# A change to a kernel

A Trainium2 kernel in raw Bass for eight cores. Each change is traced through the code before it is run; then its result is given, and at the end why.

## The inputs

From the reference program:

~~~python
kernel_name = 'mk_flamingo_gated_d1_seqx_r8_214b67'
~~~

The reference program's inputs, by name, type and shape, before any split over the cores:

~~~text
x: float32 [32, 64, 256]
ctx_2048: float32 [32, 64, 256]
g_xattn: float32 [1]
g_ffn: float32 [1]
L0_xattn_Wq: float32 [512, 64]
L0_xattn_Wkv: float32 [1024, 64]
L0_xattn_Wout: float32 [64, 512]
L0_xattn_bout: float32 [64]
L0_ffn_gate_w: float32 [8, 256]
L0_ffn_w1: float32 [8, 128, 256]
L0_ffn_w2: float32 [8, 256, 128]
L0_ffn_w3: float32 [8, 128, 256]
L0_ffn_ws1: float32 [128, 256]
L0_ffn_ws2: float32 [256, 128]
L0_ffn_ws3: float32 [128, 256]
~~~

## The kernel

This version passes the check below. Parts that the changes do not touch are left out, as marked.

~~~python
from contextlib import ExitStack
import numpy as np
import concourse.bass as bass
from concourse import mybir
F32 = mybir.dt.float32
F32R = mybir.dt.float32r
ALU = mybir.AluOpType
ACT = mybir.ActivationFunctionType
AX = mybir.AxisListType
CORES = 8
P = 128
B_ALL, C, N = 32, 64, 256
B = B_ALL // CORES
HEADS, DH = 8, 64
E_ROUTED, INTER = 8, 128
EXPERTS = E_ROUTED + 1
D = N
PAIRS = B // 2
TOK = B * C
JB = N // P
DB = D // P
EPS = 1e-5
LAG = 2
SECONDS_AFTER = {4: [0], 5: [1], 6: [2, 3], 7: [4], 8: [5, 6], 9: [7], 10: [8]}
SPLIT_AFTER = {4: [2], 5: [3, 4], 6: [5], 7: [6]}
ADDED_AFTER = {3: [0], 4: [1], 5: [2], 6: [3], 7: [4], 8: [5, 6]}
LATE = EXPERTS - 2
EARLY = 4
BUSY = {"start": 18, "products": 3, "keys": 2, "tokens": 1}
G_BUFS = LAG + 1
SPLIT_IN = {1: [0], 2: [1], 3: [2], 4: [3], 5: [4, 5], 6: [6], 7: []}
LOW_IN = {1: [], 2: [0, 1], 3: [], 4: [2, 3], 5: [4, 5], 6: [], 7: [6]}
AT_ONCE = 1
W_COLS = 2 * DB * INTER + D
UC = C + 1
K_ID, K_EARLIER = 0, P
K_GATE = K_EARLIER + E_ROUTED ** 2
K_BO = K_GATE + 2
K_ROUTE = K_BO + 1
K_COLS = K_ROUTE + DB * E_ROUTED
HALF = HEADS // 2
HALVES, DUOS = 2 * B, 4 * B
LAST = B - 1
TURNS = range(1, HALVES)
STEP = C // 2
MAX_ROWS = C + STEP + 1
COLS = 64
GROUPS = [(0, 1, 2), (3, 4, 5), (6, 7)]
LAST_GROUPS = [(0, 1), (2, 3), (4,), (5,), (6,), (7,)]
NG = len(GROUPS)
LAST_BANKS = NG * LAST + len(LAST_GROUPS) - 2
RING_PAIRS = 3
def uses_in(n):
    scores, maxima, keys = -n % RING_PAIRS, (1 - n) % RING_PAIRS, (2 - n) % RING_PAIRS
    other = [("V", (n + 1) // 2, keys)] if n % 2 else [("Y", 0, keys)] if n == HALVES - 2 else []
    if n == 1:
        uses = [("S", 2 * n + 3, maxima), ("G", n + 2, keys), ("P", 2 * n + 1, scores), ("S", 2 * n + 4, maxima), *other, ("M", n + 1, scores)]
    elif n == HALVES - 1:
        uses = [("P", 2 * n, scores), ("X", 0, maxima), ("P", 2 * n + 1, scores)]
    else:
        uses = [("P", 2 * n, scores), ("G", n + 2, keys), ("S", 2 * n + 3, maxima), ("M", n + 1, maxima if n == HALVES - 2 else scores if other else keys)]
        uses += [*other, ("S", 2 * n + 4, maxima), ("P", 2 * n + 1, scores)]
    many = {"P": DUOS, "S": 2 * HALVES, "G": HALVES, "V": B, "M": HALVES, "Y": 1, "X": 1}
    return [((use, i), pair) for use, i, pair in uses if i < many[use] and (use, i) not in HEAD]
HEAD = {("G", 0): 0, ("S", 0): 1, ("S", 1): 2, ("G", 1): 0, ("P", 0): 1, ("M", 0): 2, ("S", 2): 0, ("P", 1): 1, ("S", 3): 2,
        ("G", 2): 0, ("M", 1): 1, ("S", 4): 1, ("P", 2): 2}
PAIRS_USED = [*HEAD.items()] + [use for n in TURNS for use in uses_in(n)]
RING, PAIR_OF = [[used[k] for used in PAIRS_USED] for k in range(2)]
RING_AT = {use: n for n, use in enumerate(RING)}
EARLIER = [max((m for m in range(n) if PAIR_OF[m] == PAIR_OF[n]), default=None) for n in range(len(RING))]
def groups_of(b):
    return GROUPS if b < LAST else LAST_GROUPS
def group_of(b, h):
    grp = [h in heads for heads in groups_of(b)].index(True)
    return groups_of(b)[grp], NG * b + grp
def normed(m):
    return m + 1 if m < NG * LAST else NG * LAST + LAST_GROUPS[m - NG * LAST][-1] + 1
def shape_constants():
    k = np.zeros((P, K_GATE), np.float32)
    k[:, K_ID:K_ID + P] = np.eye(P)
    k[:, K_EARLIER:K_GATE] = np.tri(E_ROUTED, k=-1).reshape(-1)
    return k
def need(eng, sem, value):
    if value > 0:
        eng.wait_ge(sem, value)
def build(nc, wqk, wvo, small, xc, xres, w_all, out):
    with ExitStack() as stack:
        def sb(name, shape, dt=F32):
            return stack.enter_context(nc.sbuf_tensor(name, shape, dt))
        def sem(name):
            return stack.enter_context(nc.semaphore(name))
# ... lines 92 to 101 left out
        nl = sb("nl", [P, HEADS, C], F32R)
        tg = sb("tg", [P, 2])
        tgb = sb("tgb", [P, 1])
        warm = sb("warm", [P, 1])
# ... lines 106 to 118 left out
        xl = [sb(f"xl{b}", [P, N], F32R) for b in range(B)]
        ch = [None] + [sb(f"ch{b}", [P, N], F32R) for b in range(1, B)]
        cl = [None] + [sb(f"cl{b}", [P, N], F32R) for b in range(1, B)]
        kh = [sb(f"kh{q}", [P, 2, N], F32R) for q in range(3)]
        kl = [sb(f"kl{q}", [P, 2, N], F32R) for q in range(3)]
# ... lines 124 to 157 left out
        ring_banks = stack.enter_context(nc.psum_tensor("ring_banks", [P, RING_PAIRS, 2, 512], F32))
        pa_banks = stack.enter_context(nc.psum_tensor("pa_banks", [P, 2, 512], F32))
        pa = [pa_banks[:, t, :] for t in range(2)]
        phu = [ring_banks[:, 2, 0, :], ring_banks[:, 2, 1, :], ring_banks[:, 0, 1, :], ring_banks[:, 1, 1, :]]
        def gate_of(e):
            return phu[e % len(phu)][:, 0:TOK]
        def up_of(e):
            return phu[(e + (e == EXPERTS - 1)) % len(phu)][:, TOK:2 * TOK]
        def hidden_of(e):
            return {LATE: phu[3][:, 0:TOK], EXPERTS - 1: phu[0][:, TOK:2 * TOK]}[e] if e >= LATE else g[e % G_BUFS][:, :]
        def by_tokens(e):
            return phu[e].rearrange("p (t m i) -> p t m i", t=PAIRS, i=INTER)
        def by_pairs(t):
            return t.rearrange("p (t i) -> p t i", t=PAIRS)
        def gate_and_up(e):
            return [by_tokens(e)[:, :, m, :] for m in range(2)] if e < EARLY else [by_pairs(gate_of(e)), by_pairs(up_of(e))]
        py = [pa, [ring_banks[:, q, 0, :] for q in range(2)]]
        def result_of(e, t):
            return (phu[2 + t] if e == LATE else py[t][min(e, LATE) % 2])[:, 0:D]
        mprod = ring_banks[:, 2, :, 0:HEADS // 4 * C].rearrange("p i (k c) -> p i k c", c=C)
        nprod = pa_banks[:, :, 0:HEADS // 2 * C].rearrange("p o (k c) -> p o k c", c=C)
        wvo_in, small_in, x0_in, c0_in, xc1_in, xc_in, xr_in = (sem(f"{n}_in") for n in ("wvo", "small", "x0", "c0", "xc1", "xc", "xr"))
        wqk_in = [sem(f"wqk_in{i}") for i in range(2)]
# ... lines 181 to 184 left out
        mz_done = sem("mz_done")
        tanh_done = sem("tanh_done")
        tg_done = sem("tg_done")
        mprod_done = sem("mprod_done")
# ... lines 189 to 192 left out
        nf_done = sem("nf_done")
        first_values = sem("first_values")
        nh_done = sem("nh_done")
        nl_done = sem("nl_done")
# ... lines 197 to 206 left out
        ring_filled = sem("ring_filled")
        kh_done = sem("kh_done")
        kl_done = sem("kl_done")
        u_done = sem("u_done")
        max_done = sem("max_done")
        mi_done = sem("mi_done")
        first_maxima = sem("first_maxima")
        first_in = sem("first_in")
        exp_done = sem("exp_done")
        av_filled = sem("av_filled")
        rz_done = sem("rz_done")
# ... lines 218 to 259 left out
        def rows_of(g):
            return slice(C * g, C * g + C)
        def ring_of(use, i):
            return ring_banks[:, PAIR_OF[RING_AT[use, i]], :, :]
        def filled(eng, use, i):
            eng.wait_ge(ring_filled, RING_AT[use, i] + 1)
        def turned_rows(t):
            return ring_banks[:, 0, 1, 0:D].rearrange("p (d i) -> p d i", i=P) if t < PAIRS - 1 else pa_banks[:, 0:DB, 0:P]
        def by_duos(t):
            return t[:, :, :].rearrange("r (i p g) c -> r p i (g c)", p=2, g=2)
        def by_halves(t):
            return t.rearrange("r p (i g) c -> r p i (g c)", g=2)
        def w1_of(w, m, db):
            return w[:, (m * DB + db) * INTER:(m * DB + db + 1) * INTER]
        def w13_of(w, db):
            return w[:, 0:2 * DB * INTER].rearrange("p (m d i) -> p d m i", m=2, i=INTER)[:, db, :, :]
        def split_of(e):
            return (glo_early, e + 1) if e < EARLY else (glo_done, e - EARLY + 1) if e < LATE else (glo_late, e - LATE + 1)
        def w2_of(w):
            return w[:, 2 * DB * INTER:]
        def sums_bank(m):
            return ring_banks[:, m - LAST_BANKS, 0, :] if m >= LAST_BANKS else pa[m % 2]
        def group_units(t, heads):
            return t[:, 0:len(heads) * JB * UC].rearrange("p (k c) -> p k c", c=UC)
        def sums_of(t):
            return pa[1][:, N:2 * N] if t == PAIRS - 1 else ring_of("Y", t)[:, 0, 0:N]
        def logits_of(t):
            return ring_banks[:, 1, 0, E_ROUTED * t:E_ROUTED * (t + 1)]
        first_rows = ring_banks[0:MAX_ROWS, 0, :, N:N + JB * C]
        ZEROS = 3 + 2
        SEL = 1 + 4
# ... lines 291 to 312 left out
        def _(pe):
            def keep_busy(times, banks):
                for _ in range(times):
                    pe.matmul(banks[0:1, 0, 0:N], zeros[:, :], zeros[:, :].broadcast_to([P, N]), start=True, stop=True)
            def key_projections(i):
                pe.wait_ge(wqk_in[i], 16)
                for k in range(2 * i, 2 * i + 2):
                    for odd in range(2):
                        rows = rows_of(odd)
                        mm = pe.matmul(mprod[rows, i, k - 2 * i, :], wqk_s[rows, k, 0:C], wqk_s[rows, k, C:2 * C], start=True, stop=True)
                mm.then_inc(mprod_done, 1)
            def value_projections():
                pe.wait_ge(wvo_in, 16)
                for k in range(HEADS // 2):
                    for to in range(2):
                        for odd in range(2):
                            rows = rows_of(odd)
                            mm = pe.matmul(nprod[rows_of(to), odd, k, :], wvo_s[rows, k, 0:C], wvo_s[rows, k, C:2 * C], start=True, stop=True)
                mm.then_inc(nprod_done, 1)
            order = iter(RING)
            def ring(use, i):
                if (use, i) not in RING_AT:
                    return
                assert next(order) == (use, i)
                turn = RING_AT[use, i]
                if EARLIER[turn] is not None:
                    last, j = RING[EARLIER[turn]]
                    pe.wait_ge(*{"P": (exp_done, j + 1), "S": (max_done, j + 1), "G": (kl_done, j + 1), "V": (u_done, j + 1),
                                 "M": (mi_done, j + 1), "Y": (res_done, j + 1), "X": (xt_done, j + 1)}[last])
                product = {"P": duo_scores, "S": hi_scores, "G": keys, "V": values, "M": max_rows, "Y": turn_sums, "X": turn_tokens}[use]
                product(ring_of(use, i), i).then_inc(ring_filled, 1)
            def keys(banks, m):
                b, i = divmod(m, 2)
                if m == 0:
                    keep_busy(BUSY["products"], banks)
                if b == 0:
                    pe.wait_ge(mf_done, i + 1)
                    pe.wait_ge(c0_in, 16)
                    for p in range(2):
                        rows = rows_of(p)
                        heads = mf[rows, 2 * i:2 * i + 2, :].rearrange("r k c -> r (k c)")
                        mm = pe.matmul(banks[:, p, 0:N], heads, xc_s[rows, 0, 1, :], start=True, stop=True)
                    return mm
                pe.wait_ge(ml_done, 1)
                pe.wait_ge(ch_done, b)
                for step, (w, moving) in enumerate(((mh, ch), (ml, ch), (mh, cl))):
                    if step == 2:
                        pe.wait_ge(cl_done, b)
                    for p in range(2):
                        rows = rows_of(p)
                        heads = w[rows, 2 * i:2 * i + 2, :].rearrange("r k c -> r (k c)")
                        mm = pe.matmul(banks[:, p, 0:N], heads, moving[b][rows, :], start=(step == 0), stop=(step == 2))
                return mm
            def values(banks, b):
                pe.wait_ge(nh_done, 1)
                pe.wait_ge(cl_done, b)
                for step, (rows_t, w) in enumerate(((ch, nh), (cl, nh), (ch, nl))):
                    if step == 2:
                        pe.wait_ge(nl_done, 1)
                    for jb in range(JB):
                        rows = rows_of(jb)
                        mm = pe.matmul(banks[:, jb, :], rows_t[b][rows, P * jb:P * jb + P], w[rows, :, :].rearrange("r h c -> r (h c)"),
                                       start=(step == 0), stop=(step == 2))
                return mm
            def values_at_once():
                pe.wait_ge(nf_done, 1)
                for jb in range(JB):
                    rows = rows_of(jb)
                    mm = pe.matmul(pa[jb], xc_s[rows, 0, 1, P * jb:P * jb + P], nf[rows, :, :].rearrange("r h c -> r (h c)"), start=True, stop=True)
                mm.then_inc(first_values, 1)
            def hi_scores(banks, s):
                m, p = divmod(s, 2)
                b = m // 2
                if s == 0:
                    keep_busy(BUSY["keys"], banks)
                pe.wait_ge(kh_done, m + 1)
                pe.wait_ge(xh_done, b + 1)
                if s == 1:
                    pe.wait_ge(mf_done, 2)
                for ib in range(JB):
                    for g in range(2):
                        rows = rows_of(g)
                        mm = pe.matmul(banks[:, g, N * ib:N * ib + N], xh[b][rows, P * ib:P * ib + P], kh[m % 3][rows, p, :],
                                       start=(ib == 0), stop=(ib == JB - 1))
                return mm
            def turned_maxima(out, of):
                for ib in range(JB):
                    for s in range(2):
                        rows = rows_of(s)
                        mm = pe.matmul(out[:, s, C * ib:C * ib + C], of[rows, ib, 0:MAX_ROWS], ident_r[rows, C * s:C * s + C], start=True, stop=True)
                return mm
            def max_rows(banks, m):
                pe.wait_ge(max_done, 2 * (m + 1))
                return turned_maxima(banks[0:MAX_ROWS, :, 0:JB * C], nmax[m % 2])
            def first_max_rows():
                pe.wait_ge(max_done, 1)
                pe.wait_ge(kh_done, 2)
                pe.wait_ge(consts_done, 1)
                pe.wait_ge(zero_done, ZEROS)
                turned_maxima(first_rows, nmax_first).then_inc(first_maxima, 1)
            def duo_products(banks, d):
                m, p = divmod(d, 2)
                b = m // 2
                pe.wait_ge(kl_done, m + 1)
                pe.wait_ge(xl_done, b + 1)
                for step, (w, moving) in enumerate(((kh, xh), (kl, xh), (kh, xl))):
                    for jb in range(JB):
                        for g in range(2):
                            rows = rows_of(g)
                            pe.matmul(banks[:, g, N * jb:N * jb + N], w[m % 3][rows, p, P * jb:P * jb + P], moving[b][rows, :],
                                      start=(step == 0 and jb == 0), stop=False)
            def duo_scores(banks, d):
                m, p = divmod(d, 2)
                if d not in (0, 2):
                    duo_products(banks, d)
                if d == 0:
                    pe.wait_ge(sel_done, SEL)
                    pe.wait_ge(first_in, 1)
                else:
                    pe.wait_ge(mi_done, m + 1)
                rows_in = mx_first if d == 0 else mx[m % 2]
                for g in range(2):
                    rows = rows_of(g)
                    mm = pe.matmul(banks[:, g, :].rearrange("j (b i) -> j b i", i=N), sel[rows, p, :],
                                   rows_in[rows, :].unsqueeze(1).broadcast_to([C, JB, N]), start=False, stop=True)
                return mm
            def weighted(d):
                if not 0 <= d < DUOS:
                    return
                b, k = divmod(d, 4)
                pe.wait_ge(exp_done, d + 1)
                if k == 0:
                    pe.wait_ge(u_done, b + 1)
                for g in range(2):
                    h = 2 * k + g
                    heads, m = group_of(b, h)
                    if h == heads[0] and 2 <= m < LAST_BANKS:
                        pe.wait_ge(norm_done, normed(m - 2))
                    units = group_units(sums_bank(m), heads)
                    for ib in range(JB):
                        for jb in range(JB):
                            for q in range(0, P, COLS):
                                mm = pe.matmul(units[q:q + COLS, JB * heads.index(h) + ib, :], ex[d % 4][:, g, jb, P * ib + q:P * ib + q + COLS], u[b % 2][:, jb, h, :],
                                               start=(jb == 0), stop=(jb == JB - 1))
                    mm.then_inc(av_filled, 1)
            def turn_sums(banks, t):
                for p in range(2):
                    pe.wait_ge(acc_done[p], t + 1)
                for ib in range(JB):
                    mm = pe.transpose(sums_of(t)[:, P * ib:P * ib + P], acc[t][:, ib, :, :].rearrange("p b c -> p (b c)"), kst[:, K_ID:K_ID + P])
                return mm
            def residual_tokens(t):
                pe.wait_ge(xr_done, 1)
                pe.wait_ge(norm_done, normed(LAST_BANKS - 2))
                pe.matmul(sums_of(t), kst[:, K_ID:K_ID + P], xr[:, t, :], start=True, stop=False)
            def add_sums(t):
                pe.wait_ge(acc_done[0], t + 1)
                pe.wait_ge(norm_done, NG * LAST + HEADS)
                for ib in range(JB):
                    mm = pe.matmul(sums_of(t)[:, P * ib:P * ib + P], acc[t][:, ib, :, :].rearrange("p b c -> p (b c)"), kst[:, K_ID:K_ID + P],
                                   start=False, stop=(ib == JB - 1))
                return mm
            def turn_tokens(banks, t):
                for db in range(DB):
                    pe.wait_ge(tn_done, DB * t + db + 1)
                    mm = pe.transpose(turned_rows(t)[:, db, :], tn[:, t, P * db:P * db + P], kst[:, K_ID:K_ID + P])
                    if db < DB - 1:
                        mm.then_inc(turn_filled, 1)
                return mm
            def route(t):
                pe.wait_ge(xt_done, t + 1)
                for db in range(DB):
                    gate_t = kst[:, K_ROUTE + E_ROUTED * db:K_ROUTE + E_ROUTED * (db + 1)]
                    mm = pe.matmul(logits_of(t), xt[:, db, P * t:P * t + P], gate_t, start=(db == 0), stop=(db == DB - 1))
                return mm
            def hidden_by_tokens(e, t):
                cols, products = slice(P * t, P * t + P), by_tokens(e)[:, t, :, :]
                pe.wait_ge(wl_done, e + 1)
                if e == 2 and t < PAIRS - 1:
                    pe.wait_ge(xt_done, 1)
                for db in range(DB):
# ... lines 494 to 500 left out
            def turn_hidden(e):
                pe.wait_ge(g_done, e + 1)
                for t in range(PAIRS):
                    mm = pe.transpose(phu[e][:, P * t:P * t + P], g[e % G_BUFS][:, P * t:P * t + P], kst[:, K_ID:K_ID + P])
                mm.then_inc(hidden_turned, 1)
            def first(e):
                pe.wait_ge(wl_done, e + 1)
                if e - len(phu) in range(EARLY):
                    pe.wait_ge(glo_early, e - len(phu) + 1)
                else:
                    need(pe, g_done, e - len(phu) + 1 + (e == EXPERTS - 1))
                for m, bank_ in enumerate((gate_of(e), up_of(e))):
# ... lines 513 to 515 left out
                    for db in range(DB):
                        mm = pe.matmul(bank_, w1_of(w_hi[e], m, db), xtl[:, db, :], start=False, stop=(db == DB - 1))
                    if e == EXPERTS - 1 and m == 0:
                        mm.then_inc(gate_filled, 1)
                mm.then_inc(hu_filled, 1)
            pe.wait_ge(nothing_done, 1)
            keep_busy(BUSY["start"], ring_of("G", 0))
            key_projections(0)
            ring("G", 0)
            key_projections(1)
            ring("S", 0)
            ring("S", 1)
            ring("G", 1)
            value_projections()
            first_max_rows()
            pe.wait_ge(max_done, 1)
            duo_products(ring_of("P", 0), 0)
            ring("P", 0)
            values_at_once()
            ring("M", 0)
            ring("S", 2)
            ring("P", 1)
            ring("S", 3)
            ring("G", 2)
            weighted(0)
            ring("M", 1)
            pe.wait_ge(max_done, 4)
            duo_products(ring_of("P", 2), 2)
            ring("S", 4)
            ring("P", 2)
            for n in TURNS:
                if n > 1:
                    ring("P", 2 * n)
                if n == 1:
                    ring("S", 2 * n + 3)
                    weighted(1)
                    ring("G", n + 2)
                    ring("P", 2 * n + 1)
                    ring("S", 2 * n + 4)
                    ring("V", 1)
                    weighted(2)
                    ring("M", n + 1)
                    continue
                ring("G", n + 2)
                ring("S", 2 * n + 3)
                weighted(2 * n - 1)
                if n < HALVES - 1:
                    weighted(2 * n)
                ring("M", n + 1)
                if n % 2:
                    ring("V", (n + 1) // 2)
                if n == HALVES - 2:
                    ring("Y", 0)
                if n == HALVES - 1:
                    ring("X", 0)
                ring("S", 2 * n + 4)
                ring("P", 2 * n + 1)
            weighted(DUOS - 2)
            weighted(DUOS - 1)
            residual_tokens(PAIRS - 1)
            hidden_by_tokens(0, 0)
            add_sums(PAIRS - 1).then_inc(ring_filled, 1)
            for e in range(1, EARLY - 1):
                hidden_by_tokens(e, 0)
            route(0)
            keep_busy(BUSY["tokens"], pa_banks)
            turn_tokens(None, PAIRS - 1).then_inc(ring_filled, 1)
            hidden_by_tokens(EARLY - 1, 0)
            def second(e):
                pe.wait_ge(*split_of(e))
                if e == 0:
                    pe.wait_ge(lg_done, 1)
                for t in range(PAIRS):
                    if e != LATE:
                        need(pe, (y2_done[0], ys_done)[t], min(e, LATE) - 1)
                    rows, y = slice(P * t, P * t + P), result_of(e, t)
                    pe.matmul(y, gh[e % G_BUFS][:, rows], w2_of(w_hi[e]), start=True, stop=False)
                    pe.matmul(y, gh[e % G_BUFS][:, rows], w2_of(w_lo[e]), start=False, stop=False)
                    mm = pe.matmul(y, gl[e % G_BUFS][:, rows], w2_of(w_hi[e]), start=False, stop=True)
                    mm.then_inc(y2_filled[t], 1)
            for e in range(EARLY):
# ... lines 597 to 604 left out
                for done in SECONDS_AFTER[e]:
                    second(done)
                if e - LAG < EARLY:
                    turn_hidden(e - LAG)
        @block.scalar
        def _(act):
            def context_high(b):
                act.wait_ge(*((xc1_in, 16) if b == 1 else (xc_in, 16)))
                act.activation(ch[b][:, :], xc_s[:, b, 1, :], ACT.Copy).then_inc(ch_done, 1)
            def key_weights(i):
                act.wait_ge(mprod_done, i + 1)
                act.activation(mf[:, 2 * i:2 * i + 2, :], mprod[:, i, :, :], ACT.Copy).then_inc(mf_done, 1)
            def value_weights():
                act.wait_ge(nprod_done, 1)
                act.activation(by_duos(nf), by_halves(nprod), ACT.Copy).then_inc(nf_done, 1)
            def keys_high(m):
                if not 0 <= m < HALVES:
                    return
                filled(act, "G", m)
                act.activation(kh[m % 3][:, :, :], ring_of("G", m)[:, :, 0:N], ACT.Copy).then_inc(kh_done, 1)
            def max_in(m):
                if not 0 <= m < HALVES:
                    return
                filled(act, "M", m)
                if m < 2:
                    act.wait_ge(mz_done, m + 2)
                act.activation(mx[m % 2][0:MAX_ROWS, :].rearrange("r (b s i) -> r b s i", s=2, i=C),
                               ring_of("M", m)[0:MAX_ROWS, :, 0:JB * C].rearrange("r s (b i) -> r b s i", i=C), ACT.Copy).then_inc(mi_done, 1)
            def first_max_in():
                act.wait_ge(first_maxima, 1)
                act.wait_ge(mz_done, 1)
                act.activation(mx_first[0:MAX_ROWS, :].rearrange("r (b s i) -> r b s i", s=2, i=C),
                               first_rows.rearrange("r s (b i) -> r b s i", i=C), ACT.Copy).then_inc(first_in, 1)
            def expo(d):
                if not 0 <= d < DUOS:
                    return
                filled(act, "P", d)
                need(act, av_filled, 2 * (d - 4) + 2)
                act.activation(ex[d % 4][:, :, :, :].rearrange("j g b i -> j g (b i)"), ring_of("P", d), ACT.Exp).then_inc(exp_done, 1)
            def values_out(b):
                if b >= B:
                    return
                if b == 0:
                    act.wait_ge(first_values, 1)
                else:
                    filled(act, "V", b)
                need(act, av_filled, HEADS * (b - 1))
                act.wait_ge(tanh_done, 1)
                act.activation(u[b % 2][:, :, :, 0:C], (pa_banks[:, :, :] if b == 0 else ring_of("V", b)).rearrange("p b (h c) -> p b h c", c=C), ACT.Copy, scale=tg[:, 0:1]).then_inc(u_done, 1)
            def weights_high(e):
                act.wait_ge(w_in[e], 16)
                act.activation(w_hi[e][:, :], w_raw[e][:, :], ACT.Copy).then_inc(wh_done, 1)
            def turned_high(t):
                if t < PAIRS - 1:
                    filled(act, "X", t)
                    act.activation(xth[:, :, P * t:P * t + P], turned_rows(t), ACT.Copy).then_inc(xth_done, DB)
                    return
                for db in range(DB):
                    act.wait_ge(*((turn_filled, (DB - 1) * t + db + 1) if db < DB - 1 else (ring_filled, len(RING) + 2)))
                    act.activation(xth[:, db, P * t:P * t + P], turned_rows(t)[:, db, :], ACT.Copy).then_inc(xth_done, 1)
            def turned(t):
                act.wait_ge(xtl_done, DB * (t + 1))
                act.activation(xt[:, :, P * t:P * t + P], turned_rows(t), ACT.Copy).then_inc(xt_done, 1)
            act.dma_start(xc_s[:, 0, 0, :], xc[:, 0, 0, :]).then_inc(x0_in, 16)
            act.dma_start(xc_s[:, 0, 1, :], xc[:, 0, 1, :]).then_inc(c0_in, 16)
            key_weights(0)
            keys_high(0)
            key_weights(1)
            act.wait_ge(mf_done, 2)
            act.activation(mh[:, :, :], mf[:, :, :], ACT.Copy).then_inc(mh_done, 1)
            keys_high(1)
            value_weights()
            first_max_in()
            act.wait_ge(small_in, 16)
            act.activation(tg[:, :], kst[:, K_GATE:K_GATE + 2], ACT.Tanh).then_inc(tanh_done, 1)
            expo(0)
            max_in(0)
            context_high(1)
            values_out(0)
            expo(1)
            keys_high(2)
            max_in(1)
            act.wait_ge(nf_done, 1)
            act.activation(nh[:, :, :], nf[:, :, :], ACT.Copy).then_inc(nh_done, 1)
            for n in TURNS:
                expo(2 * n)
                keys_high(n + 2)
                if n % 2 and (n + 3) // 2 < B:
                    context_high((n + 3) // 2)
                if n == 1:
                    expo(2 * n + 1)
                    values_out(1)
                    max_in(n + 1)
                    weights_high(0)
                    continue
                for e in SPLIT_IN[n]:
                    weights_high(e)
                max_in(n + 1)
                if n % 2:
                    values_out((n + 1) // 2)
                if n == HALVES - 1:
                    turned_high(0)
                expo(2 * n + 1)
            turned(0)
            for e in range(HALVES - 1, EXPERTS):
                weights_high(e)
            act.activation(warm[:, :], tg[:, 0:1], ACT.Silu).then_inc(table_done, 1)
            act.wait_ge(bnt_done, PAIRS)
            act.activation(x1[:, PAIRS - 1, :], sums_of(PAIRS - 1), ACT.Copy).then_inc(res_done, 1)
            turned_high(PAIRS - 1)
            turned(PAIRS - 1)
            def silu(e):
                act.wait_ge(*((hu_filled, e + 1) if e < EXPERTS - 1 else (gate_filled, 1)))
                need(act, g_done, e - 1)
                act.activation(by_pairs(hs[e % 2][:, :]), gate_and_up(e)[0], ACT.Silu).then_inc(silu_done, 1)
            def hidden_high(e):
                act.wait_ge(*((hidden_turned, e + 1) if e < EARLY else (g_done, e + 1)))
                need(act, y2_filled[1], e - G_BUFS + 1)
                act.activation(gh[e % G_BUFS][:, :], phu[e][:, 0:TOK] if e < EARLY else hidden_of(e), ACT.Copy).then_inc(ghi_done, 1)
            def result_out(e):
                act.wait_ge(y2_filled[1], e + 1)
                act.wait_ge(comb_done, 1)
                need(act, y2_done[1], e - 1)
                act.activation(ys[e % 2][:, :], result_of(e, 1), ACT.Copy, scale=comb[:, 1, e:e + 1]).then_inc(ys_done, 1)
            for e in range(EARLY):
                silu(e)
# ... lines 731 to 745 left out
        def _(dve):
# ... lines 747 to 750 left out
            def stats(b):
                dve.wait_ge(*((x0_in, 16) if b == 0 else (xc1_in, 16) if b == 1 else (xc_in, 16)))
                dve.bn_stats(bn6[:, b, :], xc_s[:, b, 0, :]).then_inc(bn_done, 1)
            def aggregate(b):
                dve.wait_ge(bn_done, b + 1)
                dve.bn_aggr(mv[:, b, :], bn6[:, b, :]).then_inc(stats_done, 1)
            def norm_high(b):
                dve.wait_ge(rstd_done, min(b + 1, 3))
                dve.tensor_scalar(xh[b][:, :], xc_s[:, b, 0, :], mv[:, b, 0:1], rstd[:, b:b + 1], ALU.subtract, ALU.mult).then_inc(xh_done, 1)
            def norm_full(b):
                dve.tensor_scalar(xn[b][:, :], xc_s[:, b, 0, :], mv[:, b, 0:1], rstd[:, b:b + 1], ALU.subtract, ALU.mult).then_inc(xn_done, 1)
            def keys_low(m):
                if not 0 <= m < HALVES:
                    return
                if m == 1:
                    dve.wait_ge(first_in, 1)
                dve.wait_ge(kh_done, m + 1)
                dve.tensor_tensor(kl[m % 3][:, :, :], ring_of("G", m)[:, :, 0:N], kh[m % 3][:, :, :].bitcast(F32), ALU.subtract).then_inc(kl_done, 1)
            def maxima(s):
                if not 0 <= s < 2 * HALVES:
                    return
                m, p = divmod(s, 2)
                filled(dve, "S", s)
                to = nmax_first if s == 0 else nmax[m % 2]
                columns = to[:, :, :].rearrange("i b (g p c) -> i g b p c", p=2, c=STEP)[:, :, :, p, 0]
                dve.tensor_reduce(columns, ring_of("S", s).rearrange("i g (b j) -> i g b j", j=N), AX.X, ALU.max, negate=True).then_inc(max_done, 1)
            def denominators(b, grp):
                heads, m = groups_of(b)[grp], NG * b + grp
                dve.wait_ge(av_filled, HEADS * b + heads[-1] + 1)
                at = JB * heads[0]
                dve.reciprocal(rz[:, b, at:at + JB * len(heads)], group_units(sums_bank(m), heads)[:, :, C]).then_inc(rz_done, 1)
            def divide(b, grp):
                heads, m = GROUPS[grp], NG * b + grp
                dve.wait_ge(rz_done, m + 1)
                need(dve, acc_done[b % 2], b // 2)
                units, at = JB * len(heads), JB * heads[0]
                dve.tensor_tensor(o[b % 2].rearrange("p h b c -> p (h b) c")[:, at:at + units, :], group_units(sums_bank(m), heads)[:, :, 0:C],
                                  rz[:, b, at:at + units].unsqueeze(2).broadcast_to([P, units, C]), ALU.mult).then_inc(norm_done, 1)
            def divide_and_add(grp):
                heads, m = groups_of(LAST)[grp], NG * LAST + grp
                dve.wait_ge(rz_done, m + 1)
                for h in heads:
                    need(dve, norm_done, NG * LAST + h if h > 0 else 0)
                    for ib in range(JB):
                        unit, at = JB * heads.index(h) + ib, JB * h + ib
                        total, part, rest = acc[LAST // 2][:, ib, LAST % 2, :], group_units(sums_bank(m), heads)[:, unit, 0:C], rz[:, LAST, at:at + 1]
                        if h == 0:
                            ins = dve.tensor_scalar(total, part, rest, None, ALU.mult)
                        else:
                            ins = dve.scalar_tensor_tensor(out=total, in0=part, scalar=rest, in1=total, op0=ALU.mult, op1=ALU.add)
                    ins.then_inc(norm_done, 1)
            def normalized(d):
                if not 0 <= d < DUOS:
                    return
                b, k = divmod(d, 4)
                if b < LAST:
                    if k > 0:
                        denominators(b, k - 1)
                        divide(b, k - 1)
                else:
                    for grp, heads in enumerate(LAST_GROUPS):
                        if heads[-1] // 2 == k:
                            denominators(b, grp)
                            divide_and_add(grp)
            def residual(t):
                filled(dve, "Y", t)
                dve.wait_ge(xr_done, 1)
                dve.tensor_tensor(x1[:, t, :], sums_of(t), xr[:, t, :], ALU.add).then_inc(res_done, 1)
            def token_stats(t):
                if t < PAIRS - 1:
                    dve.wait_ge(res_done, t + 1)
                else:
                    dve.wait_ge(ring_filled, len(RING) + 1)
                dve.bn_stats(bn6t[:, t, :], x1[:, t, :] if t < PAIRS - 1 else sums_of(t)).then_inc(bnt_done, 1)
                dve.wait_ge(bnt_done, t + 1)
                dve.bn_aggr(mvt[:, t, :], bn6t[:, t, :]).then_inc(statt_done, 1)
            def token_norm(t):
                dve.wait_ge(res_done, t + 1)
                dve.wait_ge(rstdt_done, t + 1)
                for db in range(DB):
                    cols = slice(P * db, P * db + P)
                    dve.tensor_scalar(tn[:, t, cols], x1[:, t, cols], mvt[:, t, 0:1], rstdt[:, t:t + 1], ALU.subtract, ALU.mult).then_inc(tn_done, 1)
            def turned_low(t):
                cols = slice(P * t, P * t + P)
                if t < PAIRS - 1:
                    dve.wait_ge(xth_done, DB * (t + 1))
                    dve.tensor_tensor(xtl[:, :, cols], turned_rows(t), xth[:, :, cols].bitcast(F32), ALU.subtract).then_inc(xtl_done, DB)
                    return
                for db in range(DB):
                    dve.wait_ge(xth_done, DB * t + db + 1)
                    dve.tensor_tensor(xtl[:, db, cols], turned_rows(t)[:, db, :], xth[:, db, cols].bitcast(F32), ALU.subtract).then_inc(xtl_done, 1)
            def logits_out():
                dve.wait_ge(ring_filled, len(RING) + 3)
                dve.tensor_copy(logit[:, :, :].rearrange("p t e -> p (t e)"), ring_banks[:, 1, 0, 0:PAIRS * E_ROUTED]).then_inc(lg_done, 1)
# ... lines 845 to 848 left out
            keys_low(0)
            maxima(0)
            maxima(1)
            keys_low(1)
            stats(1)
            aggregate(1)
            maxima(2)
            maxima(3)
            norm_high(1)
            keys_low(2)
            maxima(4)
            for n in TURNS:
# ... lines 861 to 888 left out
                if n == 4:
                    dve.wait_ge(tanh_done, 1)
                    dve.tensor_tensor(tgb[:, :], tg[:, 0:1], kst[:, K_BO:K_BO + 1], ALU.mult).then_inc(tg_done, 1)
                    dve.tensor_copy(comb[:, :, 0], tg[:, 1:2].broadcast_to([P, PAIRS])).then_inc(tg_done, 1)
            normalized(DUOS - 2)
            normalized(DUOS - 1)
# ... lines 895 to 897 left out
            def hidden_up(e):
                dve.wait_ge(silu_done, e + 1)
                if e == EXPERTS - 1:
                    dve.wait_ge(hu_filled, e + 1)
                if e >= G_BUFS:
                    dve.wait_ge(*split_of(e - G_BUFS))
                dve.tensor_tensor(by_pairs(hidden_of(e)), by_pairs(hs[e % 2][:, :]), gate_and_up(e)[1], ALU.mult).then_inc(g_done, 1)
            def hidden_low_early(e):
                dve.wait_ge(ghi_done, e + 1)
                dve.tensor_tensor(gl[e % G_BUFS][:, :], phu[e][:, 0:TOK], gh[e % G_BUFS][:, :].bitcast(F32), ALU.subtract).then_inc(glo_early, 1)
            def add_expert(e, t):
                dve.wait_ge(y2_filled[t], e + 1)
                need(dve, y2_done[t], e)
                dve.scalar_tensor_tensor(out=x1[:, t, :], in0=result_of(e, t), scalar=comb[:, t, e:e + 1], in1=x1[:, t, :],
                                         op0=ALU.mult, op1=ALU.add).then_inc(y2_done[t], 1)
            def over_experts(t):
                return t[:, :].unsqueeze(2).broadcast_to([P, PAIRS, E_ROUTED])
            def hidden_low_late(e):
                dve.wait_ge(ghi_done, e + 1)
                dve.tensor_tensor(gl[e % G_BUFS][:, :], hidden_of(e), gh[e % G_BUFS][:, :].bitcast(F32), ALU.subtract).then_inc(glo_late, 1)
# ... lines 918 to 968 left out
        def _(pool):
# ... lines 970 to 981 left out
            def rstd_of(bs, at):
                pool.wait_ge(stats_done, bs.stop)
                pool.tensor_tensor(ve[:, bs], mv[:, bs, 1], eps[:, bs], ALU.add).then_inc(ve_done, 1)
                pool.wait_ge(ve_done, at + 2)
                pool.tensor_tensor(rstd[:, bs], ve[:, bs], minus_half[:, bs], ALU.pow).then_inc(rstd_done, 1)
            def context_low(b):
                pool.wait_ge(ch_done, b)
                pool.tensor_tensor(cl[b][:, :], xc_s[:, b, 1, :], ch[b][:, :].bitcast(F32), ALU.subtract).then_inc(cl_done, 1)
            def x_low(b):
                pool.wait_ge(xn_done, b + 1)
                pool.wait_ge(xh_done, b + 1)
                pool.tensor_tensor(xl[b][:, :], xn[b][:, :], xh[b][:, :].bitcast(F32), ALU.subtract).then_inc(xl_done, 1)
            def weights_low(e):
                pool.wait_ge(wh_done, e + 1)
                pool.tensor_tensor(w_lo[e][:, :], w_raw[e][:, :], w_hi[e][:, :].bitcast(F32), ALU.subtract).then_inc(wl_done, 1)
            def add_first_heads(b):
                pool.wait_ge(norm_done, NG * b + 2)
                s = o[b % 2].rearrange("p h b c -> p h (b c)")
                pool.tensor_tensor(s[:, 0:3, :], s[:, 0:3, :], s[:, 3:6, :], ALU.add).then_inc(add_done, 1)
                pool.wait_ge(add_done, 2 * b + 1)
                pool.tensor_tensor(s[:, 0, :], s[:, 0, :], s[:, 2, :], ALU.add).then_inc(add_done, 1)
            def add_last_heads(b):
                pool.wait_ge(norm_done, NG * (b + 1))
                pool.wait_ge(add_done, 2 * (b + 1))
                pool.tensor_tensor(o[b % 2][:, 0:2, :, :], o[b % 2][:, 0:2, :, :], o[b % 2][:, HEADS - 2:HEADS, :, :], ALU.add).then_inc(two_done, 1)
                pool.wait_ge(two_done, b + 1)
                pool.tensor_tensor(acc[b // 2][:, :, b % 2, :], o[b % 2][:, 0, :, :], o[b % 2][:, 1, :, :], ALU.add).then_inc(acc_done[b % 2], 1)
            def residual_x():
                pool.wait_ge(xr_in, 16)
                pool.wait_ge(tg_done, 1)
                pool.tensor_tensor(xr[:, :, :].rearrange("p t d -> p (t d)"), xr[:, :, :].rearrange("p t d -> p (t d)"),
                                   tgb[:, :].broadcast_to([P, PAIRS * D]), ALU.add).then_inc(xr_done, 1)
            def token_rstd(t):
                pool.wait_ge(statt_done, t + 1)
                pool.tensor_tensor(vet[:, t:t + 1], mvt[:, t, 1:2], eps[:, 0:1], ALU.add).then_inc(vet_done, 1)
                pool.wait_ge(vet_done, t + 1)
                pool.tensor_tensor(rstdt[:, t:t + 1], vet[:, t:t + 1], minus_half[:, 0:1], ALU.pow).then_inc(rstdt_done, 1)
            rstd_of(slice(0, 1), 1)
            x_low(0)
            pool.wait_ge(small_in, 16)
            pool.tensor_scalar(ident_r[:, :], kst[:, K_ID:K_ID + P], 1.0, None, ALU.mult).then_inc(consts_done, 1)
            pool.wait_ge(mh_done, 1)
            pool.tensor_tensor(ml[:, :, :], mf[:, :, :], mh[:, :, :].bitcast(F32), ALU.subtract).then_inc(ml_done, 1)
# ... lines 1025 to 1056 left out
            def hidden_low(e):
                pool.wait_ge(ghi_done, e + 1)
                need(pool, y2_filled[1], e - G_BUFS + 1)
                pool.tensor_tensor(gl[e % G_BUFS][:, :], g[e % G_BUFS][:, :], gh[e % G_BUFS][:, :].bitcast(F32), ALU.subtract).then_inc(glo_done, 1)
            def add_result(e):
                pool.wait_ge(ys_done, e + 1)
                need(pool, y2_done[1], e)
                pool.tensor_tensor(x1[:, 1, :], x1[:, 1, :], ys[e % 2][:, :], ALU.add).then_inc(y2_done[1], 1)
# ... lines 1065 to 1073 left out
def kernel(**inputs):
    from concourse import bacc
    from concourse.bass_utils import run_bass_kernel_spmd
    def get(name):
        return np.ascontiguousarray(inputs[name])
    def by_pairs(w):
        return w.reshape(HEADS // 2, P, C).transpose(1, 0, 2)
# ... lines 1081 to 1089 left out
    shared = {
        "wqk": np.concatenate([wk, by_pairs(wq)], axis=2), "wvo": np.concatenate([wv, wo_t], axis=2),
        "small": np.concatenate([shape_constants(), np.tile(gates, (P, 1)), np.concatenate([bout, bout])[:, None], gate_t], axis=1),
# ... lines 1093 to 1095 left out
    def of_core(core):
        xs, cs = (t[B * core:B * core + B].transpose(1, 0, 2) for t in (x, ctx))
        rows = np.stack([xs, cs], axis=2)
        tokens = x[B * core:B * core + B].reshape(PAIRS, P, N).transpose(1, 0, 2)
        own = {"xc": np.concatenate([rows, rows]), "xres": tokens}
        return {f"in_{k}": np.ascontiguousarray(a) for k, a in (shared | own).items()}
# ... lines 1102 to 1104 left out
    args = [nc.dram_tensor(f"in_{k}", arrays[0][f"in_{k}"].shape, F32, kind="ExternalInput").ap() for k in names]
    out = nc.dram_tensor("out", (P, PAIRS, N), F32, kind="ExternalOutput").ap()
# ... lines 1107 to 1110 left out
~~~

## The check

Each version is built for the chip and then run in the instruction-level simulator with its race detector on. The run must end, and the outputs must be finite and agree with the reference within bounds. A version can fail by a data race, a semaphore race, a deadlock, NaN or inf, wrong values, a read of memory that it has not written, or a refusal by the build. The simulator fills memory that was never written with NaN and refuses most reads of bytes that still belong to an earlier tile.

## Change 1, to the kernel above

~~~diff
--- before.py
+++ after.py
@@ -52,15 +52,15 @@
 RING_PAIRS = 3
 def uses_in(n):
     scores, maxima, keys = -n % RING_PAIRS, (1 - n) % RING_PAIRS, (2 - n) % RING_PAIRS
-    other = [("V", (n + 1) // 2, keys)] if n % 2 else [("Y", 0, keys)] if n == HALVES - 2 else []
+    other = [("Y", 0, keys)] if n == HALVES - 2 else []
     if n == 1:
-        uses = [("S", 2 * n + 3, maxima), ("G", n + 2, keys), ("P", 2 * n + 1, scores), ("S", 2 * n + 4, maxima), *other, ("M", n + 1, scores)]
+        uses = [("S", 2 * n + 3, maxima), ("G", n + 2, keys), ("V", n - 1, keys), ("P", 2 * n + 1, scores), ("S", 2 * n + 4, maxima), ("M", n + 1, scores)]
     elif n == HALVES - 1:
         uses = [("P", 2 * n, scores), ("X", 0, maxima), ("P", 2 * n + 1, scores)]
     else:
-        uses = [("P", 2 * n, scores), ("G", n + 2, keys), ("S", 2 * n + 3, maxima), ("M", n + 1, maxima if n == HALVES - 2 else scores if other else keys)]
+        uses = [("P", 2 * n, scores), ("G", n + 2, keys), ("V", n - 1, keys), ("S", 2 * n + 3, maxima), ("M", n + 1, maxima if other else keys)]
         uses += [*other, ("S", 2 * n + 4, maxima), ("P", 2 * n + 1, scores)]
-    many = {"P": DUOS, "S": 2 * HALVES, "G": HALVES, "V": B, "M": HALVES, "Y": 1, "X": 1}
+    many = {"P": DUOS, "S": 2 * HALVES, "G": HALVES, "V": 2 * LAST, "M": HALVES, "Y": 1, "X": 1}
     return [((use, i), pair) for use, i, pair in uses if i < many[use] and (use, i) not in HEAD]
 HEAD = {("G", 0): 0, ("S", 0): 1, ("S", 1): 2, ("G", 1): 0, ("P", 0): 1, ("M", 0): 2, ("S", 2): 0, ("P", 1): 1, ("S", 3): 2,
         ("G", 2): 0, ("M", 1): 1, ("S", 4): 1, ("P", 2): 2}
@@ -68,6 +68,10 @@
 RING, PAIR_OF = [[used[k] for used in PAIRS_USED] for k in range(2)]
 RING_AT = {use: n for n, use in enumerate(RING)}
 EARLIER = [max((m for m in range(n) if PAIR_OF[m] == PAIR_OF[n]), default=None) for n in range(len(RING))]
+def beside_keys(v):
+    return ("G", v + 3) in RING_AT
+def values_done(b, half):
+    return 1 + (2 * (b - 1) + half + 1 if b > 0 else 0)
 def groups_of(b):
     return GROUPS if b < LAST else LAST_GROUPS
 def group_of(b, h):
@@ -335,11 +339,13 @@
                     return
                 assert next(order) == (use, i)
                 turn = RING_AT[use, i]
-                if EARLIER[turn] is not None:
+                if EARLIER[turn] is not None and not (use == "V" and beside_keys(i)):
                     last, j = RING[EARLIER[turn]]
-                    pe.wait_ge(*{"P": (exp_done, j + 1), "S": (max_done, j + 1), "G": (kl_done, j + 1), "V": (u_done, j + 1),
+                    pe.wait_ge(*{"P": (exp_done, j + 1), "S": (max_done, j + 1), "G": (kl_done, j + 1), "V": (u_done, j + 2),
                                  "M": (mi_done, j + 1), "Y": (res_done, j + 1), "X": (xt_done, j + 1)}[last])
-                product = {"P": duo_scores, "S": hi_scores, "G": keys, "V": values, "M": max_rows, "Y": turn_sums, "X": turn_tokens}[use]
+                    if last == "V" and beside_keys(j):
+                        pe.wait_ge(kl_done, j + 4)
+                product = {"P": duo_scores, "S": hi_scores, "G": keys, "V": half_values, "M": max_rows, "Y": turn_sums, "X": turn_tokens}[use]
                 product(ring_of(use, i), i).then_inc(ring_filled, 1)
             def keys(banks, m):
                 b, i = divmod(m, 2)
@@ -363,7 +369,8 @@
                         heads = w[rows, 2 * i:2 * i + 2, :].rearrange("r k c -> r (k c)")
                         mm = pe.matmul(banks[:, p, 0:N], heads, moving[b][rows, :], start=(step == 0), stop=(step == 2))
                 return mm
-            def values(banks, b):
+            def half_values(banks, v):
+                b, half = v // 2 + 1, v % 2
                 pe.wait_ge(nh_done, 1)
                 pe.wait_ge(cl_done, b)
                 for step, (rows_t, w) in enumerate(((ch, nh), (cl, nh), (ch, nl))):
@@ -371,7 +378,8 @@
                         pe.wait_ge(nl_done, 1)
                     for jb in range(JB):
                         rows = rows_of(jb)
-                        mm = pe.matmul(banks[:, jb, :], rows_t[b][rows, P * jb:P * jb + P], w[rows, :, :].rearrange("r h c -> r (h c)"),
+                        heads = w[rows, HALF * half:HALF * (half + 1), :].rearrange("r h c -> r (h c)")
+                        mm = pe.matmul(banks[:, jb, N:2 * N], rows_t[b][rows, P * jb:P * jb + P], heads,
                                        start=(step == 0), stop=(step == 2))
                 return mm
             def values_at_once():
@@ -441,8 +449,8 @@
                     return
                 b, k = divmod(d, 4)
                 pe.wait_ge(exp_done, d + 1)
-                if k == 0:
-                    pe.wait_ge(u_done, b + 1)
+                if k % 2 == 0:
+                    pe.wait_ge(u_done, values_done(b, k // 2))
                 for g in range(2):
                     h = 2 * k + g
                     heads, m = group_of(b, h)
@@ -550,20 +558,19 @@
                     ring("S", 2 * n + 3)
                     weighted(1)
                     ring("G", n + 2)
+                    ring("V", n - 1)
                     ring("P", 2 * n + 1)
                     ring("S", 2 * n + 4)
-                    ring("V", 1)
                     weighted(2)
                     ring("M", n + 1)
                     continue
                 ring("G", n + 2)
+                ring("V", n - 1)
                 ring("S", 2 * n + 3)
                 weighted(2 * n - 1)
                 if n < HALVES - 1:
                     weighted(2 * n)
                 ring("M", n + 1)
-                if n % 2:
-                    ring("V", (n + 1) // 2)
                 if n == HALVES - 2:
                     ring("Y", 0)
                 if n == HALVES - 1:
@@ -620,7 +627,10 @@
             def keys_high(m):
                 if not 0 <= m < HALVES:
                     return
-                filled(act, "G", m)
+                if m >= 3:
+                    act.wait_ge(u_done, m - 1)
+                else:
+                    filled(act, "G", m)
                 act.activation(kh[m % 3][:, :, :], ring_of("G", m)[:, :, 0:N], ACT.Copy).then_inc(kh_done, 1)
             def max_in(m):
                 if not 0 <= m < HALVES:
@@ -641,16 +651,18 @@
                 filled(act, "P", d)
                 need(act, av_filled, 2 * (d - 4) + 2)
                 act.activation(ex[d % 4][:, :, :, :].rearrange("j g b i -> j g (b i)"), ring_of("P", d), ACT.Exp).then_inc(exp_done, 1)
-            def values_out(b):
-                if b >= B:
+            def first_values_out():
+                act.wait_ge(first_values, 1)
+                act.wait_ge(tanh_done, 1)
+                act.activation(u[0][:, :, :, 0:C], pa_banks[:, :, :].rearrange("p b (h c) -> p b h c", c=C), ACT.Copy, scale=tg[:, 0:1]).then_inc(u_done, 1)
+            def half_values_out(v):
+                if v >= 2 * LAST:
                     return
-                if b == 0:
-                    act.wait_ge(first_values, 1)
-                else:
-                    filled(act, "V", b)
+                b, half = v // 2 + 1, v % 2
+                filled(act, "V", v)
                 need(act, av_filled, HEADS * (b - 1))
-                act.wait_ge(tanh_done, 1)
-                act.activation(u[b % 2][:, :, :, 0:C], (pa_banks[:, :, :] if b == 0 else ring_of("V", b)).rearrange("p b (h c) -> p b h c", c=C), ACT.Copy, scale=tg[:, 0:1]).then_inc(u_done, 1)
+                act.activation(u[b % 2][:, :, HALF * half:HALF * (half + 1), 0:C],
+                               ring_of("V", v)[:, :, N:2 * N].rearrange("p b (h c) -> p b h c", c=C), ACT.Copy, scale=tg[:, 0:1]).then_inc(u_done, 1)
             def weights_high(e):
                 act.wait_ge(w_in[e], 16)
                 act.activation(w_hi[e][:, :], w_raw[e][:, :], ACT.Copy).then_inc(wh_done, 1)
@@ -680,7 +692,7 @@
             expo(0)
             max_in(0)
             context_high(1)
-            values_out(0)
+            first_values_out()
             expo(1)
             keys_high(2)
             max_in(1)
@@ -688,20 +700,18 @@
             act.activation(nh[:, :, :], nf[:, :, :], ACT.Copy).then_inc(nh_done, 1)
             for n in TURNS:
                 expo(2 * n)
+                half_values_out(n - 1)
                 keys_high(n + 2)
                 if n % 2 and (n + 3) // 2 < B:
                     context_high((n + 3) // 2)
                 if n == 1:
                     expo(2 * n + 1)
-                    values_out(1)
                     max_in(n + 1)
                     weights_high(0)
                     continue
                 for e in SPLIT_IN[n]:
                     weights_high(e)
                 max_in(n + 1)
-                if n % 2:
-                    values_out((n + 1) // 2)
                 if n == HALVES - 1:
                     turned_high(0)
                 expo(2 * n + 1)
~~~

### Trace

1. The hunks, in order.
- `uses_in`: V leaves `other`. `("V", n - 1, keys)` follows G in turns 1 to 6, `many["V"]` becomes 6, and M takes `keys` in turns 2 to 5 (`maxima` in turn 6, `scores` in turn 1).
- New helpers `beside_keys(v)` and `values_done(b, half)`.
- PE `ring`: a V beside keys skips its bank wait. After a V, the next user waits `u_done` j+2, plus `kl_done` j+4 when beside keys.
- `half_values`: four heads, written to columns N:2N of each bank.
- `weighted`: a `u_done` wait at k = 0 and at k = 2.
- PE turn loop: V directly after G.
- ACT `keys_high`: for m >= 3 it waits `u_done` m-1 instead of G's fill.
- ACT `first_values_out` and `half_values_out` replace `values_out`; the second is called between `expo(2n)` and `keys_high(n+2)`.

2. The new ring with its pairs. HEAD is unchanged: G0:0 S0:1 S1:2 G1:0 P0:1 M0:2 S2:0 P1:1 S3:2 G2:0 M1:1 S4:1 P2:2.
- n=1: S5:0 G3:1 V0:1 P3:2 S6:0 M2:2.
- n=2: P4:1 G4:0 V1:0 S7:2 M3:0 S8:2 P5:1.
- n=3: P6:0 G5:2 V2:2 S9:1 M4:2 S10:1 P7:0.
- n=4: P8:2 G6:1 V3:1 S11:0 M5:1 S12:0 P9:2.
- n=5: P10:1 G7:0 V4:0 S13:2 M6:0 S14:2 P11:1.
- n=6: P12:0 V5:2 S15:1 M7:1 Y0:2 P13:0.
- n=7: P14:2 X0:0 P15:2.

Does PE issue this order, so that `assert next(order) == (use, i)` holds? Turn 1 issues S5, G3, V0, P3, S6, M2. Turn 2 issues P4, G4, V1, S7, M3, S8, P5. In turn 6, G8 and S16 are absent from RING_AT and return. In turn 7, V6 is absent as well. The orders agree.

3. V0 goes into pair 1 right after G3 with no wait. Can PE write the bank while ACT or DVE reads G3's keys in it? That would be the collision of the Trainium skill, "PSUM — Partial Sum Buffer", where different addresses in one bank still collide. The first reader of G3 is `keys_high(3)`, which now waits `act.wait_ge(u_done, m - 1)` = 2. `u_done` reaches 1 in `first_values_out` and 2 when `half_values_out(0)` completes, and the latter began with `filled(act, "V", v)`. So V0 is complete before the keys are read. DVE's `keys_low(3)` waits `kh_done` 4, later still, so it cannot meet ACT's read of the value half either. Middle trip: `keys_high(5)` waits `u_done` 4, which is `half_values_out(2)`. Last: `keys_high(7)` waits 6, which is v=4. For m = 0 to 2 no V shares the bank, because `beside_keys` starts at G3. There is no collision.

4. Does V's `start=True` destroy the keys? The same skill page says a first matmul clears bits over the bank, not data. G3's groups have already ended with `stop=(step == 2)`, so no later key matmul could overwrite. V's own three steps have start only at step 0 for each bank jb. Row tiles: G writes bank p from `rows_of(p)` and V writes bank jb from `rows_of(jb)`, so each bank sees one row tile across both products. Columns 256:512 hold 4*64 = 256 fp32, within the bank. The data survive.

5. Who reuses each pair, and is every reader finished?
- P4 follows V0 on pair 1: `u_done` 2 and `kl_done` 4; v=0 gives `u_done` 2, and `keys_low(3)` gives `kl_done` 4.
- M3 follows V1: `u_done` 3, `kl_done` 5 (G4).
- M4 follows V2: 4 and 6 (G5). M5: 5 and 7. M6 after V4: 6 and 8 (G7, the last).
- V5 is not beside keys (G8 does not exist), so it takes the ordinary wait: pair 2's last user S14, `max_done` 15.
- Y0 follows V5: `u_done` 7, equal to 1 + 6 increments.
- P6 after M3 waits `mi_done` 4; P8 after M4, 5; P10 after M5, 6; P12 after M6, 7.

All values are exact. The tail users (Y0:2, M7:1, X0:0, P14 and P15:2) keep their pairs, so the later MoE banks inherit the same users.

6. `u` halves. `values_done(1,0)` = 2, `values_done(1,1)` = 3, `values_done(3,1)` = 7, matching v+2 with v = 2(b-1)+half. `weighted(4)` waits 2 and `weighted(6)` waits 3; heads 0 to 3 come from k = 0, 1 and heads 4 to 7 from k = 2, 3. Is overwriting `u[0]` by b=2 safe? `half_values_out(2)` needs `av_filled` 8, all of b=0. For v=4 it needs 16, all of b=1. `weighted(4)` may read heads 0 and 1 while ACT writes heads 4 to 7 of `u[1]`; those bytes are disjoint, although the write's span interleaves over jb. Column 64, the ones, is untouched by `0:C`.

7. The removed `tanh_done` wait: `first_values_out` still waits for it on ACT before any half, so `tg` is complete for every later `scale=tg[:, 0:1]`. The output pattern is partition plus three free dims (2, 4, 64), the rank that `max_in` already writes. The operands are legal.

8. WAR on `kh[m % 3]`: `keys_high(3)` overwrites `kh[0]`, read on PE by S0, S1, P0, P1. ACT passed V0's fill, later in ring order than all of them, and matmuls complete in program order. `mx` and `nmax` rotate as before, since M and S keep their mutual order.

9. Deadlock, turn 1. PE blocks at V0 on `nh_done`, `cl_done` 1 and `nl_done` 1. `nh` is issued by ACT before TURNS, needing M1 at most, which comes earlier in PE order. `cl_done` 1 is already needed by G3. ACT then does `expo(2)` (P2 filled earlier), `half_values_out(0)`, `keys_high(3)`, `context_high(2)`, `expo(3)` (P3 comes after V0). S6 needs `kh_done` 4, available by then. The producer of `nl_done` is in left-out lines. If it stood behind `keys_low(3)` or `maxima(6)`, a cycle would follow; the printed lines show none.

10. Deadlock, later turns. `half_values_out(2)` in turn 3 needs `weighted(3)`, which PE issues in turn 2. `half_values_out(4)` in turn 5 needs `weighted(7)`, PE turn 4. V2 needs `cl_done` 2 from Pool's `context_low(2)`, which waits for `context_high(2)`, ACT turn 1; V4 needs 3, from `context_low(3)`, which waits for `context_high(3)`, ACT turn 3. M4 now waits `kl_done` 6 before S10. The old V2 stood in G5's pair directly before S10 and so waited the same `kl_done` 6, hence the DVE order already had to serve `keys_low(5)` before `maxima(10)`. V5's wait on `maxima(14)` comes before S15, just as G waits on the previous turn's last maxima elsewhere. No printed cycle arises.

11. `ring_filled` targets past the ring use `len(RING)`, so the longer ring carries through. The riskiest access is V's write into the bank of unread keys, closed by `act.wait_ge(u_done, m - 1)`. The remaining doubt is the unseen place of the `nl` subtraction and the DVE turn order. The forecast is that the version passes.

Verdict before the run: it passes the check (chance of passing: 80 in 100).

### Result

The version passed the check.

## Why change 1 passed

A near version failed with a data race:

~~~text
PsumBankConflict: PSUM bank conflict (core 0): Activation READ(ring_banks) and the earlier PE WRITE(ring_banks) both use PSUM bank 2, partitions 0-31, and nothing orders them: the earlier instruction is PE instruction #180 and engine Activation is only synchronized with PE instructions through #175.
Prior Instruction I-328 :  PE Matmult wait:S[nl_done]>=1 out=[dt.float32@ring_banks_set+1280:[[3072, 128], [1, 256]]] in=[dt.float32r@nl_set:[[512, 64], [1, 256]], dt.float32r@ch1_set:[[256, 64], [1, 128]]] start_tensor_calc=False stop_tensor_calc=True tile_size=(64, 128) tile_position=(0, 0) 
[cut]
~~~

From that version to this one:

~~~diff
--- before.py
+++ after.py
@@ -628,5 +628,8 @@
                 if not 0 <= m < HALVES:
                     return
-                filled(act, "G", m)
+                if m >= 3:
+                    act.wait_ge(u_done, m - 1)
+                else:
+                    filled(act, "G", m)
                 act.activation(kh[m % 3][:, :, :], ring_of("G", m)[:, :, 0:N], ACT.Copy).then_inc(kh_done, 1)
             def max_in(m):
@@ -698,4 +701,5 @@
             for n in TURNS:
                 expo(2 * n)
+                half_values_out(n - 1)
                 keys_high(n + 2)
                 if n % 2 and (n + 3) // 2 < B:
@@ -703,9 +707,7 @@
                 if n == 1:
                     expo(2 * n + 1)
-                    half_values_out(n - 1)
                     max_in(n + 1)
                     weights_high(0)
                     continue
-                half_values_out(n - 1)
                 for e in SPLIT_IN[n]:
                     weights_high(e)
~~~

The weakest place is turn 1. `("V", 0)` goes into pair 1 directly after `("G", 3)`, and PE takes no bank wait because `beside_keys(0)` is true. The keys fill columns 0:N and the values columns N:2N of the same two banks, so different columns give no protection. The Trainium skill's "PSUM — Partial Sum Buffer" states the rule: two engines in one bank × quadrant at once collide, whatever the addresses.

The near version let `keys_high(3)` start after `filled(act, "G", m)` alone and called `half_values_out(n - 1)` later. Its message shows an Activation read of bank 2 (pair 1, first bank) against PE #180, with Activation ordered only through #175. Offset 1280 is 1024 + 256, the value half, and the operands are `nl` and `ch1`. That is V0's fifth matmul, and #175 is likely G3's last. The unnamed read is likely the `kh` copy.

In this version `half_values_out(0)` waits for V0's fill and raises `u_done` to 2. `keys_high(3)` waits `act.wait_ge(u_done, m - 1)`, which is 2, so every V0 matmul is finished before ACT reads the keys. `keys_low(3)` waits `kh_done` 4, later still. The next user, P4, waits `u_done` 2 and `kl_done` 4. V's `start=True` clears written-bits, not key data. No chip run was made.

The trace in hindsight. The forecast was right, and its cause holds. Step 3 decided it: `keys_high(3)` waits `u_done` 2, `keys_high(5)` waits 4 and `keys_high(7)` waits 6, each met by the half-value copy of the V in that bank. Step 4 closed the bit clearing, and step 5's reuse values recount correctly, including M4 at `u_done` 4 with `kl_done` 6 and Y0 at `u_done` 7. Step 9 left the producer of `nl_done` open, and step 10 rested partly on a DVE turn order in left-out lines. The passing run settles both doubts about a hang for the simulator.

To carry over. When two products are packed into one PSUM bank and the second skips its bank wait, check that the first product's reader on another engine waits for the second product's last matmul, since disjoint columns do not prevent a bank collision.
